# A change to a kernel

A Trainium2 kernel in raw Bass. Each change is traced through the code before it is run; then its result is given, and at the end why.

## The inputs

From the reference program:

~~~python
kernel_name = 'mk_audio_tower_d2_tok_aud1d256_r4_42f6e2'
~~~

The reference program's inputs, by name, type and shape:

~~~text
x: float32 [16, 4096]
L0_attn_Q: float32 [8, 32, 64]
L0_attn_K: float32 [8, 32, 64]
L0_attn_VO: float32 [8, 64, 64]
L0_ffn_gate_w: float32 [64, 16]
L0_ffn_gate_b: float32 [16]
L0_ffn_w1: float32 [16, 64, 128]
L0_ffn_b1: float32 [16, 128]
L0_ffn_w2: float32 [16, 128, 64]
L0_ffn_b2: float32 [16, 64]
L0_ffn_gamma: float32 [64]
L0_ffn_beta: float32 [64]
L1_attn_Wqk: float32 [128, 64]
L1_attn_Wv: float32 [64, 64]
L1_attn_Wpos: float32 [8, 3]
L1_attn_bpos: float32 [8]
L1_attn_Wproj: float32 [64, 64]
L1_attn_bproj: float32 [64]
L1_attn_gating: float32 [8]
L1_ffn_router_w: float32 [8, 64]
L1_ffn_w1: float32 [8, 64, 64]
L1_ffn_b1: float32 [8, 64]
L1_ffn_w2: float32 [8, 64, 64]
L1_ffn_b2: float32 [8, 64]
~~~

## The kernel

This version passes the check below. Parts that the changes do not touch are left out, as marked.

~~~python
from contextlib import ExitStack
import numpy as np
import concourse.bass as bass
from concourse import mybir
ALU = mybir.AluOpType
ACT = mybir.ActivationFunctionType
AX = mybir.AxisListType
F32 = mybir.dt.float32
F32R = mybir.dt.float32r
BF16 = mybir.dt.bfloat16
U32 = mybir.dt.uint32
P = 128
# ... lines 13 to 20 left out
D = WIN
WALL = 16 * P + 4 * P
Q0, K0, V0 = 0, 256, 512
# ... lines 24 to 27 left out
NT = 2 * B
H = 8
PAIRS = H // 2
UNITS = B * PAIRS
CH = 8
TC = NT // CH
EPS = 1e-5
# ... lines 35 to 39 left out
def bc(ap, shape):
    return ap.broadcast_to(shape)
# ... lines 42 to 44 left out
    def __init__(self, eng, sem):
        self.eng, self.sem, self.n, self.base = eng, sem, 0, 0
# ... lines 47 to 58 left out
def tower(nc, x, taps, consts, w_raw, gate_b0, w1_01, b1_0, w2_0, b2_0, gamma,
          split_sel, wpos, wproj, bproj, b1_1, w2_1, b2_1, out):
    with ExitStack() as ctx:
        def sb(name, shape, dt=F32):
            return ctx.enter_context(nc.sbuf_tensor(name, shape, dt))
        ps = ctx.enter_context(nc.psum_tensor("ps", [P, 8, 512], F32))
        res = sb("res", [P, NT, D])
        vall = sb("vall", [P, 2, H, B, D // H])
        cols_area = sb("cols_area", [P, B + 1, 2 * P])
        xab = cols_area[:].rearrange("p b q -> p (b q)").bitcast(BF16).rearrange("p (k b q) -> p k b q", k=2, b=B + 1)
        columns = [xab[:, k, 0:B].rearrange("p b q -> p (b q)").rearrange("p (c q) -> p c q", c=CH) for k in range(2)]
        cst = sb("cst", [P, consts.shape[1]])
        ident_b = sb("ident_b", [P, P], BF16)
        fold = sb("fold", [P, D])
        small = sb("small", [P, 5 + H])
        rowsc = sb("rowsc", [P, 3, NT])
        w64 = sb("w64", [P, 3, W64], BF16)
# ... lines 76 to 80 left out
        bprojb = sb("bprojb", [P, D])
        gb = sb("gb", [P, 2, D])
        posw = sb("posw", [P, 5, H])
        gbs = sb("gbs", [P, 16])
        b1s = [sb("b1s0", [P, 16]), sb("b1s1", [P, 4])]
        w2s = [sb("w2s0", [P, 16, D]), sb("w2s1", [P, 4, D])]
        wall = sb("wall", [P, WALL])
        wst = [wall[:, 0:16 * P], wall[:, 16 * P:WALL]]
        gates = sb("gates", [P, 24])
        b2s = sb("b2s", [P, 8])
        b2p = sb("b2p", [3 * 32, D], BF16)
        selb = sb("selb", [3 * 8, 4, P], BF16)
        big = sb("big", [P, 8 * 2048])
        mid = sb("mid", [P, 6 * 1024])
        pos_t = sb("pos_t", [P, H, 2, 256])
        tail = sb("tail", [P, 2 * 256 + 64 + 2 * 512])
        x2 = big[:, 11264:15360].rearrange("p (t a d) -> p t a d", t=NT, a=2)
        column_rest = [tail[:, 576:1088], tail[:, 1088:1600], big[:, 15360:15872], big[:, 15872:16384]]
# ... lines 99 to 102 left out
        o_sel1 = o_dist + 2 * 256
# ... lines 104 to 110 left out
        def sem(name):
            held.append(nc.alloc_semaphore(name))
            return held[-1]
        def phase(program):
            program()
            nc.clear_and_free_semaphores(held)
            held.clear()
            nc.all_engine_barrier()
        def chain(eng, name):
            return Chain(eng, sem(name))
        def tokens():
# ... lines 122 to 146 left out
            with nc.Block() as block:
# ... lines 148 to 178 left out
                    def squares(g):
                        act.wait_ge(s_ft, g + 1)
                        nc.scalar.activation(power[:, g // 2, 8 * (g % 2):8 * (g % 2) + 8],
                                             ps[:, 4 + g].rearrange("p (b k) -> p b k", b=8), ACT.Square).then_inc(s_pw, 1)
# ... lines 183 to 212 left out
                def _(dve):
# ... lines 214 to 263 left out
                    rows = res[:].rearrange("p (b t) d -> p t b d", t=2)
# ... lines 265 to 269 left out
                def _(pool):
                    link = chain(pool, "tok_pool")
                    nc.gpsimd.memset(wps[:], 0.0).then_inc(s_wz, 1)
                    link(nc.gpsimd.memset(xab[:, :, B], 0.0))
                    pool.wait_ge(s_cst, 16)
                    link(nc.gpsimd.tensor_copy(ident_b[:], ident))
                    link(nc.gpsimd.tensor_tensor(fold[:], ident[:, 0:D], ident[:, D:P], ALU.add))
                    pool.wait_ge(s_md, 1)
                    link(nc.gpsimd.tensor_tensor(lo[0:D], raw_rest[0:D], md[0:D], ALU.subtract))
                @block.tensor
                def _(pe):
                    def turn(g):
                        for n, m in enumerate((3, 2, 0)):
                            pe.wait_ge(s_prod, 3 * g + n + 1)
                            for c in range(4):
                                pair = product[g % 2][m].rearrange("p b j -> p (b j)")[:, P * c:P * c + P]
                                last = nc.tensor.matmul(ps[:, g, P * c:P * c + P], pair, ident, start=(n == 0 and c == 0), stop=(n == 2 and c == 3))
                        last.then_inc(s_z, 1)
# ... lines 288 to 294 left out
                    for g in range(GROUPS + 1):
                        if g < GROUPS:
                            turn(g)
# ... lines 298 to 448 stand in the diff
                self.parts = work[:, 0:6 * n].rearrange("p (t s) -> p t s", t=n)
                self.both = work[:, 6 * n:8 * n].rearrange("p (t s) -> p t s", t=n)
                self.var, self.rs, self.nh = (work[:, 8 * n + k * n:9 * n + k * n] for k in range(3))
                self.step = work[:, 11 * n:11 * n + 1]
                self.shift, self.minus = work[:, 12 * n:13 * n], work[:, 13 * n:14 * n]
                self.s_half_way = sem(tag + "_norm_shift")
                self.s_var, self.s_rs, self.s_nh = sem(tag + "_norm_var"), sem(tag + "_norm_rsd"), sem(tag + "_minus_half")
# ... lines 456 to 462 left out
            def variance(self):
# ... lines 464 to 467 left out
                nc.vector.tensor_scalar(self.var, self.both[:, :, 1], EPS, None, ALU.add).then_inc(self.s_var, 1)
            def root(self, pool, i):
                pool.wait_ge(self.s_var, i + 1)
                nc.gpsimd.tensor_tensor(self.rs, self.var, self.nh, ALU.pow).then_inc(self.s_rs, 1)
            def root_and_shift(self, pool, i):
                pool.wait_ge(self.s_var, i + 1)
                nc.gpsimd.tensor_tensor(self.rs, self.var, self.nh, ALU.pow).then_inc(self.s_half_way, 1)
                pool.wait_ge(self.s_half_way, 2 * i + 1)
                nc.gpsimd.tensor_tensor(self.shift, self.both[:, :, 0], self.rs, ALU.mult).then_inc(self.s_half_way, 1)
                pool.wait_ge(self.s_half_way, 2 * i + 2)
                nc.gpsimd.tensor_tensor(self.shift, self.minus, self.shift, ALU.subtract).then_inc(self.s_rs, 1)
            def normed(self, out_, tiles, t):
                return nc.vector.tensor_scalar(out_, tiles, self.both[:, t, 0:1], self.rs[:, t:t + 1], ALU.subtract, ALU.mult)
# ... lines 481 to 485 left out
        gamma_beta = bass.AP(tensor=gamma.tensor, offset=0, ap=[[0, P], [D, 2], [1, D]])
        pos_in = bass.AP(tensor=wpos.tensor, offset=0, ap=[[0, P], [H, 5], [1, H]])
        bproj = bass.AP(tensor=bproj.tensor, offset=0, ap=[[0, P], [1, D]])
# ... lines 489 to 491 left out
        def attention0_and_experts0(block, later):
            scale = D ** -0.5
            QUADS = 2
# ... lines 495 to 505 left out
            xs = [take_a(256).bitcast(BF16).rearrange("p (k q) -> p k q", k=2) for _ in range(2)]
# ... lines 507 to 513 left out
            M = ps[:, 7]
            OT = ps[:, 7, 0:2 * D].rearrange("p (t d) -> p t d", t=2)
            s_xs, s_pr, s_out = (sem("L0_" + n) for n in ("xs_ready", "projected", "projection_in_sbuf"))
            s_S, s_mx, s_E, s_inv, s_A, s_AT, s_at = (sem("L0_" + n) for n in (
                "scores", "minus_max", "exps", "inverse_sums", "probabilities", "probabilities_turned", "turned_in_sbuf"))
            s_PV, s_O, s_OT, s_add = (sem("L0_" + n) for n in ("outputs", "outputs_in_sbuf", "outputs_turned", "added"))
            s_pad, s_nx, s_scaled = sem("L0_padded"), sem("L0_next_normed"), sem("L0_next_scaled")
            link = chain(nc.vector, "L0_dve")
# ... lines 522 to 527 stand in the diff
                par, g = at(k)
                return (KN, 1 - par) if g == 0 else (V1N, 1 - par)
# ... lines 530 to 532 left out
            E = 16
            DUOS = E // 2
            RING = 4
# ... lines 536 to 543 left out
            xc = [tile(9344), tile(9856)]
# ... lines 545 to 558 left out
            s_xf, s_tr, s_xc = (sem("e0_" + n) for n in ("x_fetched", "x_turned", "x_columns"))
# ... lines 560 to 571 left out
            def _(pe):
# ... lines 573 to 624 left out
                def duos(c, q):
                    known = isinstance(c, int)
                    for e in range(DUOS):
# ... lines 628 to 630 left out
                        elif not known or c < CH - 1:
                            pe.wait_ge(s_xc, c + 2)
# ... lines 633 to 640 left out
                        if e == TURN_SUM and (not known or c >= 1):
# ... lines 642 to 660 stand in the diff
                    for tq in range(2):
                        for i in range(4):
                            r = slice(32 * i, 32 * i + 32)
                            last = nc.tensor.matmul(S[:, i, tq], q32[par][r, g, P * tq:P * tq + P], k32[par][r, g], start=True, stop=True)
                    last.then_inc(s_S, 1)
                def turn(r, R):
                    pe.wait_ge(s_A, R + 1)
                    for j in range(2):
                        if not isinstance(R, int) or R >= 1:
                            pe.wait_ge(s_at, 2 * R - 1 + j)
                        for c in range(2):
                            for tq in range(2):
                                last = nc.tensor.transpose(AT[:, j, c, P * tq:P * tq + P], e_sb[r % 4][:, j, tq, P * c:P * c + P], ident)
                        last.then_inc(s_AT, 1)
# ... lines 675 to 689 left out
                def slot(j, k, more=True, route=None):
                    N = 2 * QUADS * j + k
# ... lines 692 to 694 left out
                    if more or k < 2 * QUADS - 1:
                        pe.wait_ge(s_E, 2 * N + 2)
                        if g == 1:
                            pe.wait_ge(s_out, 2 * N + 4)
# ... lines 699 to 706 stand in the diff
                        pe.wait_ge(s_out, 2 * N + (2 if not more and par == 1 else 6))
                        outputs_turn(1 - par)
                    if not known or N >= 1:
                        outputs(2 * k - 1, 2 * N - 1)
                    if route:
# ... lines 712 to 718 stand in the diff
                    turn(2 * k + 1, 2 * N + 1)
                    if g == 0:
# ... lines 721 to 734 stand in the diff
                with pe.Fori(1, B // 2 - 1) as j:
# ... lines 736 to 739 left out
                for c in range(2):
                    pe.wait_ge(s_nx, 2 * c + 2)
                    pe.wait_ge(s_E, 4 * B - 1)
                    for k in range(TC):
                        last = nc.tensor.transpose(ps[:, c, P * k:P * k + P], x2[:, TC * c + k].rearrange("p a d -> p (a d)"), ident)
# ... lines 745 to 750 stand in the diff
                outputs_turn((B - 1) % 2)
# ... lines 752 to 764 left out
            def _(act):
                def columns_out(c, q):
                    act.wait_ge(s_tr, c + 1)
                    if not isinstance(c, int) or c >= 2:
                        act.wait_ge(s_h, DUOS * (c - 1))
                    nc.scalar.activation(xc[q], X if not isinstance(c, int) or c >= 2 else ps[:, c], ACT.Copy).then_inc(s_xc, 1)
                def gap(c):
                    act.wait_ge(s_dv, c + 1)
                    nc.scalar.activation(wts[:, 0], wts[:, 0], ACT.Exp).then_inc(s_ex, 1)
# ... lines 774 to 782 left out
                def next_scale(c, tiles):
                    act.wait_ge(e0_norm.s_rs, c + 1)
                    for t in tiles:
                        one = slice(TC * c + t, TC * c + t + 1)
                        nc.scalar.activation(x2[:, one], bc(res[:, one].unsqueeze(2), [P, 1, 2, D]), ACT.Identity,
                                             scale=e0_norm.rs[:, t:t + 1], bias=e0_norm.shift[:, t:t + 1]).then_inc(s_e0_nx, 1)
# ... lines 789 to 815 left out
                            weights(c + 1, 1 - q)
# ... lines 817 to 823 stand in the diff
                def exps(r, R):
                    act.wait_ge(s_mx, R + 1)
                    if not isinstance(R, int) or R >= 4:
                        act.wait_ge(s_AT, 2 * (R - 3))
                    for jj in range(2):
                        for tq in range(2):
                            last = nc.scalar.activation(e_sb[r % 4][:, jj, tq, 0:NW], S[:, 2 * (r % 2) + jj, tq, 0:NW], ACT.Exp, scale=-1.0,
                                                        bias=minus[r % 4][:, jj, tq:tq + 1], accum_out=total[r % 4][:, jj, tq:tq + 1])
                    last.then_inc(s_E, 1)
                def o_out(b, par):
# ... lines 834 to 836 left out
                    nc.scalar.activation(o_sb[par], O[:, par], ACT.Copy).then_inc(s_O, 1)
                def slot(j, k, more=True, then=None):
                    N = 2 * QUADS * j + k
# ... lines 840 to 842 left out
                    if (not known or N >= 1) and (more or (par, g) in ((0, 0), (0, 1))):
# ... lines 844 to 847 left out
                        project_out(*second_of(k - 1), FIRST + 2 * N - 1)
                    if more or par == 0:
                        if g == 0 and (not known or b >= 1):
                            act.wait_ge(s_S, 2 * b)
# ... lines 852 to 873 stand in the diff
                    for k in range(2 * QUADS):
                        slot(j, k)
                for k in range(2 * QUADS):
                    slot(B // 2 - 1, k, False, (lambda: columns_first()) if k == 2 * QUADS - 2 else None)
# ... lines 878 to 884 stand in the diff
                    duos(c, c % 2)
                later.next_scale, later.own_scale = next_scale, own_scale
            @block.vector
            def _(dve):
                def best(c):
                    dve.wait_ge(s_lg, c + 1)
                    nc.vector.tensor_tensor(lg, ROUTE(c, 2)[:, 0:TC * E].rearrange("p (t e) -> p t e", t=TC), bc(gbs[:].unsqueeze(1), [P, TC, E]), ALU.add).then_inc(s_lc, 1)
# ... lines 892 to 895 left out
                    nc.vector.tensor_tensor(wts[:, 0], v8[:, :, 1], v8[:, :, 0], ALU.subtract).then_inc(s_dv, 1)
# ... lines 897 to 983 left out
                def maxima(r):
                    a = r % 2
                    nc.vector.tensor_reduce(minus[r % 4], S[:, 2 * a:2 * a + 2, :, 0:NW], AX.X, ALU.min).then_inc(s_mx, 1)
                def inverses(r, R):
                    dve.wait_ge(s_E, R + 1)
                    if not isinstance(R, int) or R >= 4:
                        dve.wait_ge(s_A, R - 3)
                    nc.vector.reciprocal(inverse[r % 4], total[r % 4]).then_inc(s_inv, 1)
# ... lines 992 to 1001 left out
                def slot(j, k, more=True, route=None):
                    N = 2 * QUADS * j + k
# ... lines 1004 to 1007 left out
                    if unit:
# ... lines 1009 to 1014 stand in the diff
                    copy(2 * k, 2 * N)
                    if unit:
                        inverses(2 * k + 2, 2 * N + 2)
# ... lines 1018 to 1022 left out
                    if route:
                        route()
# ... lines 1025 to 1038 stand in the diff
                for k in range(2 * QUADS - 1):
                    slot(B // 2 - 1, k, False)
# ... lines 1041 to 1046 left out
                add(B - 1)
                dve.wait_ge(s_add, B)
# ... lines 1049 to 1054 stand in the diff
                later.finish, later.next_norm = finish, next_norm
            @block.gpsimd
            def _(pool):
                def fetch_chunk(c):
                    pool.wait_ge(s_tr, c)
                    nc.gpsimd.tensor_copy(xf, x2[:, span(TC * c, TC)].rearrange("p t a d -> p (t a d)")).then_inc(s_xf, 1)
# ... lines 1061 to 1073 left out
                def duos(c):
# ... lines 1075 to 1081 left out
                    for h in ((0, 1), (2,), (3,), (4,), (5,), (6,), (7,), ())[c]:
                        pos_scores(h)
# ... lines 1084 to 1092 stand in the diff
                def normalise(b):
                    norm.root(pool, b)
                    pool.wait_ge(norm.s_rs, b + 1)
                    for n in range(2):
                        t = 2 * b + n
                        last = nc.gpsimd.tensor_scalar(x2[:, t], bc(res[:, t].unsqueeze(1), [P, 2, D]), norm.both[:, n, 0:1], norm.rs[:, n:n + 1],
                                                       ALU.subtract, ALU.mult)
                    last.then_inc(s_scaled, 1)
# ... lines 1101 to 1114 stand in the diff
                            fetch(b + 2, b % 2)
# ... lines 1116 to 1134 left out
            def _(sp):
                def spread(c, q):
                    known = isinstance(c, int)
                    sp.wait_ge(s_ct, c + 1)
                    there = spread_w[span(c, 1)].rearrange("o e q -> (o e) q")
                    sp.dma_start(there, ct[q][0:E]).then_inc(s_cd, 16)
                    sp.wait_ge(s_cd, 16 * (c + 1))
                    for e in range(DUOS):
                        s = DUOS * c + e
                        if not known or s >= RING:
# ... lines 1145 to 1150 stand in the diff
                spread(1, 1)
                with sp.Fori(1, CH // 2) as j:
                    spread(2 * j, 0)
                    spread(2 * j + 1, 1)
                sp.wait_ge(s_sel, 16)
                for n in range(RING):
                    sp.wait_ge(s_cb[n], 32 * (DUOS // RING * CH))
# ... lines 1158 to 1164 left out
        def attention1_and_experts1(block, e0):
            scale = (D // H) ** -0.5
            QUADS = 2
# ... lines 1168 to 1179 left out
            xs = [take(256).bitcast(BF16).rearrange("p (k q) -> p k q", k=2) for _ in range(2)]
            o_sb = [take(512).rearrange("p (g q) -> p g q", g=QUADS) for _ in range(2)]
            rest = [take(256) for _ in range(2)]
# ... lines 1183 to 1185 left out
            RING = 8
# ... lines 1187 to 1197 left out
            Y = ps[:, 6, 384:512].rearrange("p (t d) -> p t d", t=2)
# ... lines 1199 to 1201 left out
            s_xs, s_qkp, s_hi, s_rest, s_md, s_parts = (sem("L1_" + n) for n in ("xs_ready", "qk_projected", "qk_hi", "qk_rest", "qk_mid", "parts_ready"))
            s_st, s_q, s_k = (sem("L1_" + n) for n in ("stacked", "q_in_sbuf", "k_in_sbuf"))
            s_S, s_max, s_mhl, s_mtp, s_qm = (sem("L1_" + n) for n in ("scores", "max", "max_parts", "max_turned", "q_with_max"))
            s_T, s_E, s_v, s_PV, s_O = (sem("L1_" + n) for n in ("turned_scores", "exps", "values_padded", "outputs", "outputs_in_sbuf"))
# ... lines 1206 to 1211 left out
            posT = pos_t
            pvT = [tail[:, 256 * n:256 * n + 256] for n in range(2)]
# ... lines 1214 to 1220 stand in the diff
            PART = 3 * E
            half = NT // 2
            c3 = mid[:, 3072:3072 + NT * 48].bitcast(BF16).rearrange("p (t r s) -> p t r s", t=NT, r=3)
# ... lines 1224 to 1236 left out
            s_tr, s_xc, s_lg, s_lc, s_dv, s_ex = (sem("e1_" + n) for n in ("x_turned", "x_columns", "logits", "logits_out", "gap", "gap_exp"))
            s_c3, s_ctp, s_ct, s_pad3 = (sem("e1_" + n) for n in ("weight_parts", "weights_turned", "weights_ready", "weight_parts_zeroed"))
            s_h, s_hid, s_cb, s_wgt, s_w2 = (sem("e1_" + n) for n in ("hidden", "activated", "weights_spread", "weighted", "second_done"))
            s_ysb, s_yt, s_done, s_out = (sem("e1_" + n) for n in ("sum_in_sbuf", "sum_turned", "added", "stored"))
# ... lines 1241 to 1245 left out
            def _(pe):
                def project(b, par):
                    pe.wait_ge(s_xs, b + 1)
                    if not isinstance(b, int) or b >= 1:
                        pe.wait_ge(s_rest, b)
                    if not isinstance(b, int) or b >= 4:
                        pe.wait_ge(s_otr, b - 3)
                    if not isinstance(b, int) or b >= 5:
                        pe.wait_ge(s_fin, b - 4)
                    for n, kind in enumerate((0, 0, 1)):
                        last = nc.tensor.matmul(QK, w64[:, n, QK1], xs[par][:, kind], start=(n == 0), stop=(n == 2))
                    last.then_inc(s_qkp, 1)
# ... lines 1258 to 1340 left out
                def x_columns(c):
                    if c < 2:
                        pe.wait_ge(e0.s_hid, e0.duos)
                    elif c == 2:
                        pe.wait_ge(e0.s_m, e0.duos)
                    pe.wait_ge(e0.s_e0_nx, TC * c + TC)
                    cols.turn(pe, c)
# ... lines 1348 to 1573 left out
                def high(b, par):
                    act.wait_ge(s_qkp, b + 1)
                    if not isinstance(b, int) or b >= 2:
                        act.wait_ge(s_st, PAIRS * (b - 1))
                    nc.scalar.activation(parts[par][:, 0], QK, ACT.Copy).then_inc(s_hi, 1)
# ... lines 1579 to 1663 left out
                def columns_out(c):
                    act.wait_ge(s_tr, c + 1)
                    nc.scalar.activation(xcol[:, c], ps[:, X_BANK[c]], ACT.Copy).then_inc(s_xc, 1)
# ... lines 1667 to 1928 left out
                def fetch(b, par):
                    if not isinstance(b, int) or b >= 2:
                        pool.wait_ge(s_qkp, b - 1)
                    pool.wait_ge(cols.s_lo, b // 2 + 1)
                    pool.wait_ge(cols.s_h2, b // 2 + 1)
                    nc.gpsimd.tensor_copy(xs[par], xab[:, :, b]).then_inc(s_xs, 1)
# ... lines 1935 to 2012 left out
            def _(sp):
                def store(c):
                    sp.wait_ge(s_done, c + 1)
                    for tq in range(2):
                        for first, n in ((0, 112), (112, 16 - tq)):
                            src = res[first:first + n].rearrange("p (b t) d -> p b t d", t=2)
                            sp.dma_start(out[bass.ds(2 * c, 2), P * tq + first:P * tq + first + n].rearrange("b w d -> w b d"),
                                         src[:, bass.ds(2 * c, 2), tq]).then_inc(s_out, 16)
                with sp.Fori(0, CH) as c:
                    store(c)
                sp.wait_ge(s_out, 16 * 4 * CH)
        class Later:
            pass
        def experts0_to_experts1():
            later = Later()
            with nc.Block() as block:
# ... lines 2029 to 2035 stand in the diff
    n = (SIG - 1) * UP + 1
# ... lines 2037 to 2058 left out
    cols = np.where(k < NB, np.cos(ang * k), np.sin(ang * (k - NB + 1)))
# ... lines 2060 to 2088 left out
    gamma_beta = np.stack([a["L0_ffn_gamma"], a["L0_ffn_beta"]])
# ... lines 2090 to 2104 left out
        "b2_1": np.tile(np.concatenate([a["L1_ffn_b2"]] * 3 + [np.zeros((8, D), np.float32)]), (3, 1)),
# ... lines 2106 to 2116 left out
~~~

## The check

Each version is built for the chip and then run in the instruction-level simulator with its race detector on. The run must end, and the outputs must be finite and agree with the reference within bounds. A version can fail by a data race, a semaphore race, a deadlock, NaN or inf, wrong values, a read of memory that it has not written, or a refusal by the build. The simulator fills memory that was never written with NaN and refuses most reads of bytes that still belong to an earlier tile.

## Change 1, to the kernel above

~~~diff
--- before.py
+++ after.py
@@ -298,151 +298,35 @@
                         if g >= 1:
                             transform(g - 1)
         class ColumnParts:
-            def __init__(self, tag, xa, xb, copy_on_dve):
-                self.xa, self.xb, self.copy_on_dve = xa, xb, copy_on_dve
+            def __init__(self, tag, xa, xb, banks, rests):
+                self.xa, self.xb, self.banks, self.rests = xa, xb, banks, rests
                 self.s_tr, self.s_hi, self.s_h2, self.s_r, self.s_md, self.s_lo = (
                     sem(f"{tag}_{n}") for n in ("turned", "x_hi", "x_hi_again", "x_rest", "x_mid", "x_lo"))
             def turned(self, c):
-                return ps[:, (0, 1, 5)[c % 3]]
+                return ps[:, self.banks[c % len(self.banks)]]
+            def left(self, c):
+                return self.rests[c % len(self.rests)][D:P]
             def turn(self, pe, c):
-                if c >= 3:
-                    pe.wait_ge(self.s_r, c - 2)
+                if c >= len(self.banks):
+                    pe.wait_ge(self.s_r, c - len(self.banks) + 1)
                 for k in range(TC):
                     last = nc.tensor.transpose(self.turned(c)[:, P * k:P * k + P], x2[:, TC * c + k].rearrange("p a d -> p (a d)"), ident)
                 last.then_inc(self.s_tr, 1)
             def high(self, act, c):
                 act.wait_ge(self.s_tr, c + 1)
                 nc.scalar.activation(self.xa[:, c], self.turned(c), ACT.Copy).then_inc(self.s_hi, 1)
-                if not self.copy_on_dve:
-                    nc.scalar.activation(self.xb[0:D, c], self.turned(c)[0:D], ACT.Copy).then_inc(self.s_h2, 1)
             def middle(self, act, c):
                 act.wait_ge(self.s_r, c + 1)
-                nc.scalar.activation(self.xa[D:P, c], column_rest[c % 4][D:P], ACT.Copy).then_inc(self.s_md, 1)
+                nc.scalar.activation(self.xa[D:P, c], self.left(c), ACT.Copy).then_inc(self.s_md, 1)
             def rest(self, dve, c):
                 dve.wait_ge(self.s_hi, c + 1)
-                if not self.copy_on_dve:
-                    dve.wait_ge(self.s_h2, c + 1)
-                if c >= 4:
-                    dve.wait_ge(self.s_lo, c - 3)
-                nc.vector.tensor_tensor(column_rest[c % 4][D:P], self.turned(c)[D:P], self.xa[D:P, c], ALU.subtract).then_inc(self.s_r, 1)
-                if self.copy_on_dve:
-                    nc.vector.tensor_copy(self.xb[0:D, c], self.xa[0:D, c]).then_inc(self.s_h2, 1)
+                if c >= len(self.rests):
+                    dve.wait_ge(self.s_lo, c - len(self.rests) + 1)
+                nc.vector.tensor_tensor(self.left(c), self.turned(c)[D:P], self.xa[D:P, c], ALU.subtract).then_inc(self.s_r, 1)
+                nc.vector.tensor_copy(self.xb[0:D, c], self.xa[0:D, c]).then_inc(self.s_h2, 1)
             def low(self, pool, c):
                 pool.wait_ge(self.s_md, c + 1)
-                nc.gpsimd.tensor_tensor(self.xb[D:P, c], column_rest[c % 4][D:P], self.xa[D:P, c], ALU.subtract).then_inc(self.s_lo, 1)
-        class RowParts:
-            RING = 4
-            def __init__(self, tag, ra, rb, rest, turned):
-                self.ra, self.rb, self.rest, self.turned = ra, rb, rest, turned
-                self.s_hi, self.s_h2, self.s_rest, self.s_md, self.s_lo, self.s_tr, self.s_col = (
-                    sem(f"{tag}_{n}") for n in ("x_hi", "x_hi_again", "x_rest", "x_mid", "x_lo", "parts_turned", "x_columns"))
-            def high(self, act, c, tiles):
-                nc.scalar.activation(self.ra[:, c, :, 0], tiles, ACT.Copy).then_inc(self.s_hi, 1)
-                nc.scalar.activation(self.rb[:, c, :, 0], tiles, ACT.Copy).then_inc(self.s_h2, 1)
-            def subtract(self, dve, c, tiles):
-                dve.wait_ge(self.s_hi, c + 1)
-                nc.vector.tensor_tensor(self.rest[:, c], tiles, self.ra[:, c, :, 0], ALU.subtract).then_inc(self.s_rest, 1)
-            def middle(self, act, c):
-                act.wait_ge(self.s_rest, c + 1)
-                nc.scalar.activation(self.ra[:, c, :, 1], self.rest[:, c], ACT.Copy).then_inc(self.s_md, 1)
-            def low(self, pool, c):
-                pool.wait_ge(self.s_md, c + 1)
-                nc.gpsimd.tensor_tensor(self.rb[:, c, :, 1], self.rest[:, c], self.ra[:, c, :, 1], ALU.subtract).then_inc(self.s_lo, 1)
-            def turn(self, pe, c):
-                pe.wait_ge(self.s_lo, c + 1)
-                pe.wait_ge(self.s_h2, c + 1)
-                if c >= self.RING:
-                    pe.wait_ge(self.s_col, 2 * (c - self.RING) + 2)
-                for k, rows in enumerate((self.ra, self.rb)):
-                    for t in range(TC):
-                        last = nc.tensor.transpose(self.turned[:, c % self.RING, k, P * t:P * t + P],
-                                                   rows[:, c, t].rearrange("p a d -> p (a d)"), ident_b[:])
-                last.then_inc(self.s_tr, 1)
-            def columns_out(self, dve, c):
-                dve.wait_ge(self.s_tr, c + 1)
-                for k in range(2):
-                    nc.vector.tensor_copy(columns[k][:, c], self.turned[:, c % self.RING, k]).then_inc(self.s_col, 1)
-        def attention_prep0():
-            sq = mid[:, 0:2048].rearrange("p (t d) -> p t d", t=NT)
-            xc = mid[:, 2048:4096].rearrange("p (t d) -> p t d", t=NT)
-            xr = big[:, 0:2048].rearrange("p (c t d) -> p c t d", c=CH, t=TC)
-            half_rows = lambda n: big[:, 2048 * n:2048 * n + 2048].bitcast(BF16).rearrange("p (c t a d) -> p c t a d", c=CH, t=TC, a=2)
-            rest = big[:, 6144:8192].rearrange("p (c t d) -> p c t d", c=CH, t=TC)
-            turned = ps[:, 0:4].bitcast(BF16).rearrange("p i (k q) -> p i k q", k=2)
-            s_xc, s_sq, s_var, s_sd, s_x = (sem(f"a0_{n}") for n in ("centred", "squared", "var", "sd", "normed"))
-            s_w, s_b2 = sem("a0_weights_in"), sem("a0_output_biases_in")
-            rows = RowParts("a0", half_rows(1), half_rows(2), rest, turned)
-            half = NT // 2
-            halves = [slice(0, half), slice(half, NT)]
-            mean, var, sd = rowsc[:, 0], rowsc[:, 1], rowsc[:, 2]
-            with nc.Block() as block:
-                @block.vector
-                def _(dve):
-                    link = chain(dve, "a0_dve")
-                    def normed(c):
-                        q = slice(TC * c, TC * c + TC)
-                        nc.vector.tensor_tensor(xr[:, c], xc[:, q], bc(sd[:, q].unsqueeze(2), [P, TC, D]), ALU.mult).then_inc(s_x, 1)
-                    for s in halves:
-                        link(nc.vector.tensor_reduce(mean[:, s], res[:, s], AX.X, ALU.add))
-                        link(nc.vector.tensor_scalar(mean[:, s], mean[:, s], -1.0 / D, None, ALU.mult))
-                        nc.vector.tensor_tensor(xc[:, s], res[:, s], bc(mean[:, s].unsqueeze(2), [P, half, D]), ALU.add).then_inc(s_xc, 1)
-                    for n, s in enumerate(halves):
-                        dve.wait_ge(s_sq, n + 1)
-                        link(nc.vector.tensor_reduce(var[:, s], sq[:, s], AX.X, ALU.add))
-                        nc.vector.tensor_scalar(var[:, s], var[:, s], 1.0 / D, EPS, ALU.mult, ALU.add).then_inc(s_var, 1)
-                    dve.wait_ge(s_xc, 2)
-                    for n, s in enumerate(halves):
-                        dve.wait_ge(s_sd, n + 1)
-                        link(nc.vector.reciprocal(sd[:, s], sd[:, s]))
-                    for c in range(CH + 3):
-                        if c < CH:
-                            normed(c)
-                        if 1 <= c <= CH:
-                            rows.subtract(dve, c - 1, xr[:, c - 1])
-                        if c >= 3:
-                            rows.columns_out(dve, c - 3)
-                @block.scalar
-                def _(act):
-                    for n, s in enumerate(halves):
-                        act.wait_ge(s_xc, n + 1)
-                        nc.scalar.activation(sq[:, s], xc[:, s], ACT.Square).then_inc(s_sq, 1)
-                    for n, s in enumerate(halves):
-                        act.wait_ge(s_var, n + 1)
-                        nc.scalar.activation(sd[:, s], var[:, s], ACT.Sqrt).then_inc(s_sd, 1)
-                    for c in range(CH + 1):
-                        if c < CH:
-                            act.wait_ge(s_x, c + 1)
-                            rows.high(act, c, xr[:, c])
-                        if c >= 1:
-                            rows.middle(act, c - 1)
-                @block.tensor
-                def _(pe):
-                    for c in range(CH):
-                        rows.turn(pe, c)
-                @block.gpsimd
-                def _(pool):
-                    link = chain(pool, "a0_pool")
-                    pool.wait_ge(s_b2, 16)
-                    raw_b, rest_b = (mid[0:96, 4096 + D * n:4096 + D * n + D] for n in range(2))
-                    hi, md = (mid[0:96, 4224 + D * n // 2:4224 + D * n // 2 + D // 2].bitcast(BF16) for n in range(2))
-                    link(nc.gpsimd.tensor_copy(hi, raw_b))
-                    link(nc.gpsimd.tensor_tensor(rest_b, raw_b, hi, ALU.subtract))
-                    link(nc.gpsimd.tensor_copy(md, rest_b))
-                    link(nc.gpsimd.tensor_copy(b2p[0:32], raw_b[0:32]))
-                    link(nc.gpsimd.tensor_copy(b2p[32:64], rest_b[32:64]))
-                    link(nc.gpsimd.tensor_tensor(b2p[64:96], rest_b[64:96], md[64:96], ALU.subtract))
-                    link(nc.gpsimd.tensor_copy(selb[0:24].rearrange("p e f -> p (e f)"), cst[0:24, o_sel1:o_sel1 + 4 * P]))
-                    for c in range(CH):
-                        rows.low(pool, c)
-                @block.sync
-                def _(sp):
-                    sp.dma_start(mid[0:96, 4096:4096 + D], b2_1).then_inc(s_b2, 16)
-                    sp.wait_ge(s_b2, 16)
-                    n = 0
-                    for dst, src in ((w2s[0][:], w2_0), (w2s[1][:], w2_1), (bprojb[:], bproj), (gb[:], gamma_beta), (b2s[:], b2_0), (wall[:], w1_01)):
-                        sp.dma_start(dst, src).then_inc(s_w, 16)
-                        n += 16
-                    sp.wait_ge(s_w, n)
+                nc.gpsimd.tensor_tensor(self.xb[D:P, c], self.left(c), self.xa[D:P, c], ALU.subtract).then_inc(self.s_lo, 1)
         class TileNorm:
             def __init__(self, tag, link, work, n):
                 self.link, self.n = link, n
@@ -522,6 +406,19 @@
             norm = TileNorm("L0", link, norm_work, 2)
             QN, KN, V0N, V1N = range(4)
             FIRST = 5
+            FIRST_BANK = [ps[:, n] for n in (7, 0, 7, 7)]
+            sq = mid[:, 0:2048].rearrange("p (t d) -> p t d", t=NT)
+            xcen = mid[:, 2048:4096].rearrange("p (t d) -> p t d", t=NT)
+            mean, var, sd = rowsc[:, 0], rowsc[:, 1], rowsc[:, 2]
+            PREP = [slice(0, 2 * TC), slice(2 * TC, 5 * TC), slice(5 * TC, NT)]
+            s_xc, s_sq, s_var, s_sd, s_inv0, s_x, s_xp = (sem(f"a0_{n}") for n in (
+                "centred", "squared", "var", "sd", "inverse_sd", "normed", "normed_by_gpsimd"))
+            s_b2, s_big_w = sem("a0_output_biases_in"), sem("a0_weights_in")
+            cols = ColumnParts("a0", *columns, (5, 6, 4), [pos_t[:, h].rearrange("p c q -> p (c q)") for h in range(H)])
+            def sd_at(c):
+                return bc(sd[:, TC * c:TC * c + TC].unsqueeze(2).unsqueeze(3), [P, TC, 2, D])
+            def centred_twice(c):
+                return bc(xcen[:, TC * c:TC * c + TC].unsqueeze(2), [P, TC, 2, D])
             def at(k):
                 return (k // QUADS) % 2, k % QUADS
             def first_of(k):
@@ -642,19 +539,28 @@
                             sum_turn(c - 1, 1 - q, known and c == CH - 1)
                         if e == WEIGHTS and (not known or c < CH - 1):
                             weights(c + 1)
-                def project(n, par, i):
-                    if not isinstance(i, int) or i >= 1:
+                def x_columns(c):
+                    if c < 2:
+                        pe.wait_ge(s_x, c + 1)
+                    else:
+                        pe.wait_ge(s_xp, c - 1)
+                    cols.turn(pe, c)
+                def project(n, par, i, M=M, batch=None):
+                    x_of = xs[par] if batch is None else xab[:, :, batch]
+                    if not isinstance(i, int) or i >= 3:
                         pe.wait_ge(s_out, i)
+                    elif i == 2:
+                        pe.wait_ge(s_out, 1)
                     kinds = ((0, True, False), (0, False, False), (1, False, True))
                     if n in (QN, KN):
                         for g in range(2):
                             w = (Q0 if n == QN else K0) + P * g
                             for m, (kind, start, stop) in enumerate(kinds):
-                                last = nc.tensor.matmul(M[:, 256 * g:256 * g + 256], w64[:, m, w:w + P], xs[par][:, kind], start=start, stop=stop)
+                                last = nc.tensor.matmul(M[:, 256 * g:256 * g + 256], w64[:, m, w:w + P], x_of[:, kind], start=start, stop=stop)
                     else:
                         c = n - V0N
                         for m, (kind, start, stop) in enumerate(kinds):
-                            last = nc.tensor.matmul(M, xs[par][:, kind, P * c:P * c + P], w64[:, m, V0:V0 + H * D], start=start, stop=stop)
+                            last = nc.tensor.matmul(M, x_of[:, kind, P * c:P * c + P], w64[:, m, V0:V0 + H * D], start=start, stop=stop)
                     last.then_inc(s_pr, 1)
                 def scores(k):
                     par, g = at(k)
@@ -699,8 +605,11 @@
                         scores(k + 1)
                     if more or par == 0:
                         if g == 0:
-                            pe.wait_ge(s_xs, b + 2)
+                            pe.wait_ge(s_xs, b + 1)
                         project(*first_of(k), FIRST + 2 * N)
+                    if known and N == 0:
+                        x_columns(CH - 1)
+                        pe.wait_ge(cols.s_r, CH - 1)
                     turn(2 * k, 2 * N)
                     if g == 1 and (not known or b >= 1):
                         pe.wait_ge(s_O, b)
@@ -712,7 +621,7 @@
                         route()
                     if more or (par, g) == (0, 0):
                         if g == 1:
-                            pe.wait_ge(s_xs, b + 3)
+                            pe.wait_ge(s_xs, b + 2)
                             if not known or b >= 1:
                                 pe.wait_ge(s_add, b)
                         project(*second_of(k), FIRST + 2 * N + 1)
@@ -721,14 +630,25 @@
                         if not known or N >= 1:
                             pe.wait_ge(s_out, 2 * N + 4)
                             pe.wait_ge(s_O, b)
+                        else:
+                            pe.wait_ge(cols.s_r, CH)
                     outputs(2 * k, 2 * N)
-                pe.wait_ge(s_xs, 1)
-                for n in range(4):
-                    project(n, 0, n)
-                pe.wait_ge(s_xs, 2)
-                project(QN, 1, 4)
+                x_columns(0)
+                x_columns(1)
+                pe.wait_ge(cols.s_lo, 1)
+                pe.wait_ge(cols.s_h2, 1)
+                for n in (QN, KN):
+                    project(n, 0, n, FIRST_BANK[n], 0)
                 pe.wait_ge(s_out, 2)
                 scores(0)
+                project(V0N, 0, V0N, FIRST_BANK[V0N], 0)
+                x_columns(2)
+                project(V1N, 0, V1N, FIRST_BANK[V1N], 0)
+                x_columns(3)
+                x_columns(4)
+                project(QN, 1, 4, M, 1)
+                x_columns(5)
+                x_columns(6)
                 pe.wait_ge(s_out, 4)
                 for k in range(2 * QUADS):
                     slot(0, k)
@@ -745,6 +665,7 @@
                     last.then_inc(s_tr, 1)
                 slot(B // 2 - 1, 2 * QUADS - 1, False, route=lambda: logits(0, 0))
                 outputs(2 * 2 * QUADS - 1, 4 * B - 1)
+                pe.wait_ge(s_big_w, 16 * 6)
                 hidden(0, 0, 0)
                 pe.wait_ge(s_O, B)
                 pe.wait_ge(s_add, B - 1)
@@ -817,7 +738,7 @@
                 def columns_first():
                     columns_out(0, 0)
                     columns_out(1, 1)
-                def project_out(n, par, i):
+                def project_out(n, par, i, M=M):
                     act.wait_ge(s_pr, i + 1)
                     dst = (q32, k32)[n][par].rearrange("p g q -> p (g q)") if n < V0N else val[par][:, n - V0N]
                     nc.scalar.activation(dst, M, ACT.Copy, scale=-scale if n == QN else 1.0).then_inc(s_out, 1)
@@ -852,22 +773,51 @@
                         if g == 1 and (not known or b >= 1):
                             act.wait_ge(s_PV, 2 * QUADS * b)
                         project_out(*first_of(k), FIRST + 2 * N)
+                    if known and N == 0:
+                        cols.high(act, CH - 1)
                     if more or k < 2 * QUADS - 1:
                         exps(2 * k + 2, 2 * N + 2)
+                    if known and N < 2:
+                        for c in ((4, 5), (6, 7))[N]:
+                            cols.middle(act, c)
                     if g == 0 and (not known or b >= 1):
                         o_out(b - 1, 1 - par)
                     if more or k < 2 * QUADS - 1:
                         exps(2 * k + 3, 2 * N + 3)
                     if then:
                         then()
+                def squares(n):
+                    act.wait_ge(s_xc, n + 1)
+                    nc.scalar.activation(sq[:, PREP[n]], xcen[:, PREP[n]], ACT.Square).then_inc(s_sq, 1)
+                def root(n, tiles):
+                    act.wait_ge(s_var, n + 1)
+                    nc.scalar.activation(sd[:, tiles], var[:, tiles], ACT.Sqrt).then_inc(s_sd, 1)
+                nc.scalar.activation(small[:, 3:4], small[:, 2:3], ACT.Sqrt)
+                squares(0)
+                root(0, PREP[0])
+                cols.high(act, 0)
+                cols.high(act, 1)
+                cols.middle(act, 0)
+                squares(1)
+                squares(2)
+                cols.middle(act, 1)
+                for n in (QN, KN):
+                    project_out(n, 0, n, FIRST_BANK[n])
+                root(1, slice(2 * TC, NT))
+                nc.scalar.activation(gt, posw[:, 4], ACT.Exp, scale=-1.0).then_inc(s_g, 1)
                 act.wait_ge(s_pad, 4)
-                for n in range(2):
-                    project_out(n, 0, n)
-                for n in (V0N, V1N):
-                    project_out(n, 0, n)
+                project_out(V0N, 0, V0N, FIRST_BANK[V0N])
+                exps(0, 0)
+                project_out(V1N, 0, V1N, FIRST_BANK[V1N])
+                cols.high(act, 2)
+                cols.high(act, 3)
+                exps(1, 1)
+                cols.middle(act, 2)
+                cols.high(act, 4)
                 project_out(QN, 1, 4)
-                for r in range(2):
-                    exps(r, r)
+                cols.middle(act, 3)
+                cols.high(act, 5)
+                cols.high(act, 6)
                 for k in range(2 * QUADS):
                     slot(0, k)
                 with act.Fori(1, B // 2 - 1) as j:
@@ -878,7 +828,6 @@
                 gap(0)
                 o_out(B - 1, (B - 1) % 2)
                 weights(0, 0)
-                nc.scalar.activation(gt, posw[:, 4], ACT.Exp, scale=-1.0).then_inc(s_g, 1)
                 duos(0, 0)
                 duos(1, 1)
                 for c in range(2, CH):
@@ -1009,6 +958,8 @@
                         dve.wait_ge(s_S, N + 2)
                         maxima(2 * k + 2)
                         maxima(2 * k + 3)
+                    if known and N == 0:
+                        cols.rest(dve, CH - 1)
                     if g == 1 and (not known or b >= 1):
                         add(b - 1)
                         dve.wait_ge(s_add, b)
@@ -1025,14 +976,52 @@
                     copy(2 * k + 1, 2 * N + 1)
                     if unit:
                         inverses(2 * k + 3, 2 * N + 3)
+                def averages(tiles):
+                    link(nc.vector.tensor_reduce(mean[:, tiles], res[:, tiles], AX.X, ALU.add))
+                    link(nc.vector.tensor_scalar(mean[:, tiles], mean[:, tiles], -1.0 / D, None, ALU.mult))
+                def centre(n):
+                    tiles = PREP[n]
+                    count = tiles.stop - tiles.start
+                    nc.vector.tensor_tensor(xcen[:, tiles], res[:, tiles], bc(mean[:, tiles].unsqueeze(2), [P, count, D]), ALU.add).then_inc(s_xc, 1)
+                def variances(n, tiles):
+                    dve.wait_ge(s_sq, n + 1)
+                    link(nc.vector.tensor_reduce(var[:, tiles], sq[:, tiles], AX.X, ALU.add))
+                    nc.vector.tensor_scalar(var[:, tiles], var[:, tiles], 1.0 / D, EPS, ALU.mult, ALU.add).then_inc(s_var, 1)
+                def inverse_roots(n, tiles):
+                    dve.wait_ge(s_sd, n + 1)
+                    nc.vector.reciprocal(sd[:, tiles], sd[:, tiles]).then_inc(s_inv0, 1)
+                def normed(c):
+                    dve.wait_ge(s_inv0, 1)
+                    nc.vector.tensor_tensor(x2[:, TC * c:TC * c + TC], centred_twice(c), sd_at(c), ALU.mult).then_inc(s_x, 1)
+                others = slice(2 * TC, NT)
+                averages(PREP[0])
+                centre(0)
+                averages(others)
+                variances(0, PREP[0])
+                inverse_roots(0, PREP[0])
+                dve.wait_ge(s_xc, 1)
+                normed(0)
+                normed(1)
+                centre(1)
+                cols.rest(dve, 0)
+                centre(2)
+                cols.rest(dve, 1)
+                dve.wait_ge(s_sq, 2)
+                variances(2, others)
                 for n in range(4):
                     nc.vector.memset(e_sb[n][:, :, :, NW:NW + 1], 0.0).then_inc(s_pad, 1)
                 norm.start()
+                inverse_roots(1, others)
                 dve.wait_ge(s_S, 1)
                 for r in range(2):
                     maxima(r)
-                for r in range(2):
-                    inverses(r, r)
+                cols.rest(dve, 2)
+                cols.rest(dve, 3)
+                inverses(0, 0)
+                cols.rest(dve, 4)
+                inverses(1, 1)
+                cols.rest(dve, 5)
+                cols.rest(dve, 6)
                 for k in range(2 * QUADS):
                     slot(0, k)
                 link.loop(lambda j: [slot(j, k) for k in range(2 * QUADS)], 1, B // 2 - 1, 2 * 2)
@@ -1049,6 +1038,7 @@
                 norm.stats(res[:, span(2 * (B - 1), 2)])
                 dve.wait_ge(s_nx, B - 1)
                 norm.variance()
+                dve.wait_ge(s_big_w, 16 * 6)
                 for c in range(CH):
                     duos(c, c % 2)
                 add_part(CH - 1, 1, DUOS - 1)
@@ -1084,9 +1074,26 @@
                     if c >= 2:
                         next_root(c - 2)
                 def fetch(b, par):
-                    if not isinstance(b, int) or b >= 2:
+                    if b >= 2:
                         pool.wait_ge(s_pr, 4 * (b - 1))
+                    pool.wait_ge(cols.s_lo, b // 2 + 1)
+                    pool.wait_ge(cols.s_h2, b // 2 + 1)
                     nc.gpsimd.tensor_copy(xs[par], xab[:, :, b]).then_inc(s_xs, 1)
+                def normed(c):
+                    pool.wait_ge(s_inv0, 2)
+                    pool.wait_ge(s_xc, 3)
+                    nc.gpsimd.tensor_tensor(x2[:, TC * c:TC * c + TC], centred_twice(c), sd_at(c), ALU.mult).then_inc(s_xp, 1)
+                def output_biases():
+                    pool.wait_ge(s_b2, 16)
+                    raw_b, rest_b = (mid[0:96, 4096 + D * n:4096 + D * n + D] for n in range(2))
+                    hi, md = (mid[0:96, 4224 + D * n // 2:4224 + D * n // 2 + D // 2].bitcast(BF16) for n in range(2))
+                    link_p(nc.gpsimd.tensor_copy(hi, raw_b))
+                    link_p(nc.gpsimd.tensor_tensor(rest_b, raw_b, hi, ALU.subtract))
+                    link_p(nc.gpsimd.tensor_copy(md, rest_b))
+                    link_p(nc.gpsimd.tensor_copy(b2p[0:32], raw_b[0:32]))
+                    link_p(nc.gpsimd.tensor_copy(b2p[32:64], rest_b[32:64]))
+                    link_p(nc.gpsimd.tensor_tensor(b2p[64:96], rest_b[64:96], md[64:96], ALU.subtract))
+                    link_p(nc.gpsimd.tensor_copy(selb[0:24].rearrange("p e f -> p (e f)"), cst[0:24, o_sel1:o_sel1 + 4 * P]))
                 def weigh(r, R):
                     pool.wait_ge(s_inv, R + 1)
                     nc.gpsimd.tensor_tensor(e_sb[r % 4], e_sb[r % 4], bc(inverse[r % 4].unsqueeze(3), [P, 2, 2, 256]), ALU.mult).then_inc(s_A, 1)
@@ -1101,14 +1108,28 @@
                     pool.wait_ge(s_scaled, b + 1)
                     rs = res[:, span(2 * b, 2)]
                     nc.gpsimd.tensor_tensor(rs, rs, bc(gb[:, 1].unsqueeze(1), [P, 2, D]), ALU.add).then_inc(s_nx, 1)
-                for b in range(2):
-                    fetch(b, b)
+                link_p = chain(pool, "a0_pool")
+                cols.low(pool, 0)
+                cols.low(pool, 1)
+                pool.wait_ge(cols.s_lo, 2)
+                fetch(1, 1)
+                for c in range(2, CH):
+                    normed(c)
                 pool.wait_ge(norm.s_nh, 1)
                 pool.wait_ge(s_pad, 4)
                 for b in range(B):
                     for g in range(QUADS):
                         for R in (4 * b + 2 * g, 4 * b + 2 * g + 1):
                             weigh(R, R)
+                        if b < 3:
+                            pool.wait_ge(s_A, 4 * b + 2 * g + 2)
+                            cols.low(pool, 2 * b + g + 2)
+                            pool.wait_ge(cols.s_lo, 2 * b + g + 3)
+                        if (b, g) == (3, 0):
+                            pool.wait_ge(s_A, 4 * b + 2 * g + 2)
+                            output_biases()
+                        if (b, g) == (2, 0):
+                            pool.wait_ge(s_big_w, 16 * 6)
                         if g == 0 and b >= 2:
                             normalise(b - 2)
                         if g == 1 and b + 2 < B:
@@ -1145,6 +1166,11 @@
                             sp.wait_ge(s_m, s - RING + 1)
                         for j in range(2):
                             sp.dma_start(cb[e % RING][D * j:D * j + D], bc(there[2 * e + j:2 * e + j + 1], [D, 512])).then_inc(s_cb[e % RING], 16)
+                sp.dma_start(mid[0:96, 4096:4096 + D], b2_1).then_inc(s_b2, 16)
+                for dst, src in ((w2s[0][:], w2_0), (w2s[1][:], w2_1), (bprojb[:], bproj), (gb[:], gamma_beta), (b2s[:], b2_0), (wall[:], w1_01)):
+                    sp.dma_start(dst, src).then_inc(s_big_w, 16)
+                sp.wait_ge(s_b2, 16)
+                sp.wait_ge(s_big_w, 16 * 6)
                 spread(0, 0)
                 sp.wait_ge(s_PV, 4 * B)
                 sp.dma_start(raw_sel, split_sel).then_inc(s_sel, 16)
@@ -1214,7 +1240,7 @@
             s_val, s_vo, s_pt, s_ptc = (sem("a1_" + n) for n in ("values", "values_out", "pos_turned", "pos_turned_out"))
             s_pv, s_pvs, s_pvt, s_pvo = (sem("a1_" + n) for n in ("pos_values", "pos_values_in_sbuf", "pos_values_turned", "pos_values_out"))
             s_biased = sem("a1_bias_added")
-            cols = ColumnParts("a1", *columns, copy_on_dve=True)
+            cols = ColumnParts("a1", *columns, (0, 1, 5), column_rest)
             VALUES, POS, POS_OUT = (lambda c: ps[:, (4, 7)[c % 2]]), (lambda n: ps[:, 2 + n % 2, 0:256]), (lambda n: ps[:, 2 + n % 2, 256:512])
             HALF = H // 2
             E = 8
@@ -2029,7 +2055,6 @@
                 attention0_and_experts0(block, later)
                 attention1_and_experts1(block, later)
         phase(tokens)
-        phase(attention_prep0)
         phase(experts0_to_experts1)
 def tap_table():
     f = np.float32
~~~

### Trace

1. Hunks in order.
 - ColumnParts takes `banks` and `rests`; RowParts and `attention_prep0` go, with their block, barrier, and weight waits.
 - attention0 gains `FIRST_BANK` (7,0,7,7), `sq` = mid 0:2048, `xcen` = mid 2048:4096, the `rowsc` rows, `PREP`, ten named semaphores, and `cols` on banks (5,6,4) with eight `pos_t` rests.
 - PE: `x_columns`, `project(..., M, batch)`, `s_xs` counts one lower, waits on `cols.s_r`, new prologue, `s_big_w` wait.
 - ACT: squares, roots, highs, middles, `gt` moved early. DVE: averages, centring, rests, an `s_big_w` wait.
 - Pool: `fetch` gates, `normed`, lows, `output_biases`. SP: seven loads. L1: `cols` gets its old values explicitly. The prep phase call goes.

2. Sizes. `store` covers two batches per c over CH = 8, so B = 16, NT = 32, TC = 4. `w64` rows and `fold` agree with D = 64. A chunk is 4 tiles x 128 = 512 columns, one bank, and two batches of `xab`. PREP is tiles 0:8, 8:20, 20:32, and `others` is 8:32.

3. First statistics on DVE. `averages(PREP[0])`, `centre(0)` gives s_xc 1; ACT `squares(0)` gives s_sq 1; `variances(0)` gives s_var 1; `root(0)` gives s_sd 1; the reciprocal gives s_inv0 1. Is the in-place reciprocal read back too early? The Trainium skill's VectorE page says that the DRAIN does not make a same-engine read-after-write safe. `normed` waits `s_inv0` 1, and `dve.wait_ge(s_xc, 1)` precedes it for `xcen`. Closed by those waits.

4. Second statistics. `variances(2, others)` waits s_sq 3, so both later squares are in. ACT issues `squares(1)`, `squares(2)` before `root(1, ...)`, which waits s_var 2. `inverse_roots(1, others)` waits s_sd 2, giving s_inv0 2. Pool's `normed` waits s_inv0 2 and s_xc 3; chunks 2..7 read tiles 8:32, just the range covered. The operands have three free dims (4,2,64), all in SBUF, so no PSUM operand reaches Pool.

5. Startup, can it deadlock? PE turns 0 and 1 on s_x 1 and 2. ACT highs 0 and 1, then `middle(0)` waits s_r 1; DVE reaches `rest(0)` after `centre(1)`, which needs nothing from ACT. `squares(2)` needs `centre(2)`, placed before `rest(1)`; `rest(1)` needs s_hi 2, already issued. Pool `low(0)` gives s_lo 1, so PE projects Q and K. ACT drains both, then `root(1)`. DVE pads and passes `inverse_roots(1)`, then s_S 1, from `scores(0)` after s_out 2. No cycle.

6. Startup, continued. PE `x_columns(2)` waits s_xp 1, which Pool gives after step 4 without waiting for scores. V1N waits s_out 3, supplied by ACT's V0N drain; ACT's `exps(0,0)` after it needs s_mx 1. `x_columns(3)` needs s_r 1, `(4)` needs 2, and QN of batch 1 needs s_out 4. ACT highs 2, 3, 4 precede the QN drain and PE has issued those turns. `x_columns(5)` needs s_r 3, `(6)` needs 4: DVE rests 2 and 3 need s_hi 3 and 4. Rest 4 sits after `inverses(0,0)`, which needs s_E 1, available. Rests 5 and 6 need highs 5 and 6, which follow only `middle(3)` at s_r 4. All move.

7. Projection banks. i=0 uses bank 7, i=1 bank 0, so the dropped wait for i=1 is harmless: different banks. i=2 returns to bank 7 after `s_out` 1, which is the Q drain. `scores(0)` may overwrite bank 0 only after s_out 2. i=3 and i=4 wait 3 and 4. Bank 7 never has PE and ACT together.

8. Column banks. Chunk 3 reuses bank 5 after s_r 1; `rest` itself waits s_hi, so both readers are finished. Chunk 6 is in bank 5, chunk 5 in 4, chunk 7 in 6. Slot 0 waits `cols.s_r` 7 before `turn(0,0)` and 8 before `outputs(0,0)`. The definitions of S, AT and O are left out; these waits fit S in 0:4, AT in 4:6 and O in 6, and the S indexing fills four banks. Under that placement each handover is ordered.

9. Slot 0 cycle? PE: `scores(1)`, `project` i=5, `x_columns(7)` with s_xp 6 and s_r 5. ACT drains i=5, then `high(7)`. DVE runs maxima 2 and 3 before `rest(7)`, and s_S 2 comes before PE's projection. ACT then does `exps(2)` and middles 4, 5. Nothing closes a ring.

10. `s_xs` counts. `fetch(0)` is gone; `fetch(1,1)` gives 1. PE for batch b+1 waits b+1, and for batch b+2 waits b+2: slot (0,1) waits 2, produced by `fetch(2)`. Middle trip b=7 waits 8 for batch 8. Last fetch is batch 15, count 15. Reuse: `fetch(3)` overwrites xs[1] after s_pr 8, which covers i=4..7 of batch 1.

11. Columns before fetch. At b<3 lows are 2b+g+2: 2,3,4,5,6,7. `fetch(2)` and `(3)` need s_lo 2, `fetch(4)` needs 3, `fetch(15)` needs 8. Middles 4, 5 come in ACT slot 0 and 6, 7 in slot 1, before Pool's b=1 and b=2 lows need them. Does batch 0's direct read see the low part? PE waits s_lo 1 and s_h2 1; s_lo implies s_md, s_r and s_hi. `middle` writes xa[D:P] while DVE's copy reads xa[0:D], disjoint partitions.

12. Reuse of x2 and `pos_t`. `normalise(0)` at b=2 overwrites tiles 0,1 after Pool has passed s_lo 7, hence turn 6 is finished. Later chunk 7 is overwritten far later. Eight rests need no ring wait.

13. Does attention work alias `mid`? The `take_a` lines are left out, so its placement cannot be settled. The raw biases at 4096:4352 lie past `xcen`.

14. Loads. Pool waits s_big_w 96, the full count of six, before its first visible use of `gb`; PE waits before `hidden(0,0)`; DVE before `duos`. Intermediate counts are never used. `output_biases` waits s_b2 16 and `link_p` orders its chain. Whether DVE `add` reads any of these tensors is in left-out lines; its name and semaphores suggest only OT and `res`.

15. Early `gt`: `posw` was not in the removed SP list, and the old use had no adjacent wait either; its loader is left out. `gt`'s place and the writer of `small[:, 2:3]` are left out as well. `small` has 5 + H columns, which would fit `gt`. The added semaphores number sixteen plus Pool's chain; the full total cannot be formed.

16. Values. fp32 transposes of the duplicated rows give x in both halves; hi, mid and lo splits and kinds (0,0,1) match L1's form. The riskiest new access is PE's write of AT and O over column banks 4 to 6, closed by `pe.wait_ge(cols.s_r, CH - 1)` and `pe.wait_ge(cols.s_r, CH)`. No fault was found in printed lines; left-out aliases are the remaining risk, a data race being the likeliest form. The forecast is a pass.

Verdict before the run: it passes the check (chance of passing: 80 in 100).

### Result

The version failed with a data race.

~~~text
RaceCondition: Single-core race (core 0)
READ(big) without proper synchronization with prior op WRITE(big) which is Activation instruction #391, but this READ is only synchronized with Activation instructions through #390.
Prior Instruction I-2116 : ACT Activation wait:S[e0_x_turned]>=1 out=[dt.float32@big_set+9344:[[16384, 128], [1, 512]]] in=[dt.float32@ps_set:[[4096, 128], [1, 512]], 0, 1, 0] func=ActivationFunctionType.Copy  update:S[e0_x_columns]++1
Current Instruction I-1210 :  PE Matmult wait:S[L0_exps]>=64 out=[dt.float32@ps_set+1024:[[4096, 128], [1, 16]]] in=[dt.float32@gates_set:[[24, 64], [1, 16]], dt.float32@big_set+9344:[[16384, 64], [1, 128]]] start_tensor_calc=True stop_tensor_calc=True tile_size=(64, 128) tile_position=(0, 0) 
~~~

## Trying a fix

The message says that PE's matmul I-1210 reads `big` at 9344, which is `xc[0]`, while ordered only through Activation #390; the write is Activation #391, I-2116, which increments `e0_x_columns`. The change binds `s_xc` to the semaphore `a0_centred`, but the later line `s_xf, s_tr, s_xc = (sem("e0_" + n) ...` in the same function rebinds it before the engine programs run. So the three `centre` calls raise `e0_x_columns` to 3 during startup, and PE's wait for the columns (likely in the left-out `logits`) passes before `columns_out(0, 0)`. A repair must give the centring count its own name. Renaming the five new places restores both counts and leaves the older users, some left out, untouched. No other new semaphore name is rebound in a printed line.

~~~diff
--- before.py
+++ after.py
@@ -412,5 +412,5 @@
             mean, var, sd = rowsc[:, 0], rowsc[:, 1], rowsc[:, 2]
             PREP = [slice(0, 2 * TC), slice(2 * TC, 5 * TC), slice(5 * TC, NT)]
-            s_xc, s_sq, s_var, s_sd, s_inv0, s_x, s_xp = (sem(f"a0_{n}") for n in (
+            s_centred0, s_sq, s_var, s_sd, s_inv0, s_x, s_xp = (sem(f"a0_{n}") for n in (
                 "centred", "squared", "var", "sd", "inverse_sd", "normed", "normed_by_gpsimd"))
             s_b2, s_big_w = sem("a0_output_biases_in"), sem("a0_weights_in")
@@ -788,5 +788,5 @@
                         then()
                 def squares(n):
-                    act.wait_ge(s_xc, n + 1)
+                    act.wait_ge(s_centred0, n + 1)
                     nc.scalar.activation(sq[:, PREP[n]], xcen[:, PREP[n]], ACT.Square).then_inc(s_sq, 1)
                 def root(n, tiles):
@@ -983,5 +983,5 @@
                     tiles = PREP[n]
                     count = tiles.stop - tiles.start
-                    nc.vector.tensor_tensor(xcen[:, tiles], res[:, tiles], bc(mean[:, tiles].unsqueeze(2), [P, count, D]), ALU.add).then_inc(s_xc, 1)
+                    nc.vector.tensor_tensor(xcen[:, tiles], res[:, tiles], bc(mean[:, tiles].unsqueeze(2), [P, count, D]), ALU.add).then_inc(s_centred0, 1)
                 def variances(n, tiles):
                     dve.wait_ge(s_sq, n + 1)
@@ -1000,5 +1000,5 @@
                 variances(0, PREP[0])
                 inverse_roots(0, PREP[0])
-                dve.wait_ge(s_xc, 1)
+                dve.wait_ge(s_centred0, 1)
                 normed(0)
                 normed(1)
@@ -1082,5 +1082,5 @@
                 def normed(c):
                     pool.wait_ge(s_inv0, 2)
-                    pool.wait_ge(s_xc, 3)
+                    pool.wait_ge(s_centred0, 3)
                     nc.gpsimd.tensor_tensor(x2[:, TC * c:TC * c + TC], centred_twice(c), sd_at(c), ALU.mult).then_inc(s_xp, 1)
                 def output_biases():
~~~

`e0_x_columns` again counts only `columns_out`, so a wait for 1 means that chunk 0 is in `xc[0]`, and `a0_centred` counts the three centrings that ACT, DVE and Pool wait for. The semaphore was already allocated, so the total stays. The risk is a second rebound name in a left-out line, or a later fault in the expert part that the first one hid. The reported read stands at the end of attention, so most new startup code has probably been exercised. Chance of passing: 87 in 100.

The patched version passed the check.

The run confirms that separate names for the two counts remove the reported race and that no second fault shows under this check; the patched version was not run on a chip. The patch cures the fault. It adds no wait and gives up no overlap or part of the change. The try guessed, and said so, that PE's first-chunk wait stands in the left-out `logits`. No printed place is left to mend.

## Why change 1 failed

The deciding rule is Python's, read in the code: a nested function looks up an outer name when it runs, so one name in `attention0_and_experts0` means one semaphore for all its engine bodies. Before the change the prep kept its `s_xc` in `attention_prep0`, a separate phase. A chip has the same fault, since PE may read `xc[0]` before ACT has written it: the Trainium skill's architecture page says that engines synchronize only through semaphores and calls unsynchronized access to the same memory a real hazard.

The trace in hindsight. Step 3 went wrong with "`centre(0)` gives s_xc 1", and steps 4 and 5 built on it, taking `s_xc` to mean `a0_centred` still. The check owed was a search of the enclosing function for other bindings of the name. `columns_out` increments the same name, and the printed wait `pe.wait_ge(s_xc, c + 2)` shows that PE relies on that count. The startup waits still order the centring, so tracing the prologue alone could not expose the clash. The diff's own `xcen`, beside the later `xc = [tile(9344), tile(9856)]`, was a hint.

Counts were wrong too. Step 1 said ten named semaphores; there are nine, seven plus two. Step 15 said sixteen plus Pool's chain; it is fifteen, nine plus six in `cols`, plus that chain. Step 13 put the raw biases at 4096:4352; they fill 4096:4160, and with the parts made from them the range ends at 4288, still past `xcen`. Step 16 found no fault in the printed lines although they show one. It named left-out aliases as the remaining risk and the writes over column banks 4 to 6 as the riskiest new access; the patched version passed with both as they were.

To carry over. When code moves from its own function into one shared by closures, search that function for every other binding of each new name, earlier or later, semaphores above all. Then recount every wait on the semaphore that the name finally denotes.
